# A change to a kernel

A Trainium2 kernel in raw Bass. Each change is traced through the code before it is run; then its result is given, and at the end why.

## The inputs

The reference program's inputs, by name, type and shape:

~~~text
x: float32 [50000, 128]
src: int32 [25000]
dst: int32 [25000]
edge_attr_64: float32 [25000, 64]
L0_gnn_W: float32 [128, 128]
L0_gnn_b: float32 [128]
L1_gnn_w1: float32 [320, 128]
L1_gnn_b1: float32 [128]
L1_gnn_w2: float32 [128, 128]
L1_gnn_b2: float32 [128]
L1_gnn_wg: float32 [320, 128]
L1_gnn_bg: float32 [128]
L1_gnn_wu: float32 [256, 128]
L1_gnn_bu: float32 [128]
~~~

## The kernel

This version passes the check below. Parts that the changes do not touch are left out, as marked.

~~~python
import numpy as np
import concourse.bass as bass
from concourse import mybir
from contextlib import ExitStack
F32, I32, F16, BF16 = mybir.dt.float32, mybir.dt.int32, mybir.dt.float16, mybir.dt.bfloat16
ALU, ACT = mybir.AluOpType, mybir.ActivationFunctionType
def gnn_kernel(nc, x, src, dst, edge_attr, W, b, w1, b1, w2, b2, wg, bg, wu, bu, out):
    P = 128
    N, D = x.shape
    E = src.shape[0]
    DE = edge_attr.shape[1]
    K = P - 2
    GT = 4
    T_REAL = -(-E // K)
    T = -(-T_REAL // (2 * GT)) * 2 * GT
    G = T // GT
    STEPS = G // 2
    R = 5
    RSTEPS = G // R
    assert RSTEPS * R == G
    SLOTS = T * P
    LAST_ROWS = E - (T_REAL - 1) * K
    NODE_GROUP = GT * P
    NG = -(-N // NODE_GROUP)
    NG_LAST_P = (N - (NG - 1) * NODE_GROUP) // GT
    PAIRS = NG // 2
    assert NG % 2 == 0 and 2 * STEPS == PAIRS + 1 and (N - (NG - 1) * NODE_GROUP) % GT == 0
    HI = -(-N // P)
    HC = -(-HI // P)
    NO_KEY = 65535.0
    SKIP = 70000.0
    FAR = 1.0e6
    EPS = 1e-5
    C1_TILES = T_REAL - P
    def dram(name, shape, dt):
        return nc.dram_tensor(name, shape, dt, kind="Internal").ap()
# ... lines 37 to 41 left out
    def slots_of(tab, g):
        return tab[bass.ds(g * (GT * P), GT * P), :].rearrange("(t s) d -> s t d", s=P)
    def nodes_of(tab, g, base=0, parts=P):
        return tab[bass.ds(g * NODE_GROUP + base, parts * GT), :].rearrange("(p j) d -> p (j d)", j=GT)
    ctx = ExitStack()
    with ctx:
        def sb(name, shape, dt=F32):
            return ctx.enter_context(nc.sbuf_tensor(name, shape, dt))
        def sem(name):
            return ctx.enter_context(nc.semaphore(name))
        bank = [ctx.enter_context(nc.psum_tensor(f"bank{i}", [P, 512], F32)) for i in range(8)]
        ident = sb("ident", [P, P])
        before = sb("before", [P, P])
# ... lines 55 to 71 left out
        plain_h = sb("plain_h", [P, D])
# ... lines 73 to 76 left out
        QK, QS, QD, QB, QF, QL = range(6)
# ... lines 78 to 105 left out
        s_prefill, s_pe0, s_act0 = (sem(n) for n in ("s_prefill", "s_pe0", "s_act0"))
# ... lines 107 to 112 left out
        room = sb("room", [P, 38 * GT * D])
        taken = [0, 0]
        def view(area, slots, *shape):
            lo = taken[area]
            taken[area] += slots
            assert taken[area] <= 38
            v_ = room[:, lo * GT * D:(lo + slots) * GT * D]
            if shape[0] == "rows":
                return v_.rearrange("p (u e) -> p u e", u=slots)
            if shape[0] == "tiles":
                return v_.rearrange("p (t d) -> p t d", d=D)
            return v_.rearrange("p (u t d) -> p u t d", u=slots, t=GT)
# ... lines 125 to 130 left out
        PT = 2 * GT
        ACT_TILES = 6
        nx, nz, nx1, nh, nz2, nout = ([view(0, 2, "tiles") for _ in range(2)] for _ in range(6))
# ... lines 134 to 136 left out
            def __init__(self, name, n):
                self.st = sb(name + "_st", [P, n, 6])
                self.tmp = sb(name + "_tmp", [P, 4, n])
                self.mean, self.var, self.mhalf, self.rstd = (sb(name + t, [P, n]) for t in ("_mean", "_var", "_mhalf", "_rstd"))
# ... lines 141 to 143 left out
        sN = {n: sem("n_" + n) for n in ("z1", "st1", "norm", "x1", "T", "Tev", "O", "h", "z2", "out", "out_v")}
        sN_x, sN_x1st, sN_outst = ([sem(f"n_{n}_{q}") for q in range(2)] for n in ("x", "x1st", "outst"))
# ... lines 146 to 150 left out
        AT = (0, 1, 0, 1, 2)
# ... lines 152 to 171 left out
        def steps(eng, body, count=STEPS):
            body(0)
            with eng.Fori(1, count - 1) as s:
                body(s)
            body(count - 1)
        assert STEPS % 2 == 1 and PAIRS == 2 * STEPS - 1
        HALF = STEPS // 2
        def steps_h(eng, body):
            body(0, 0, 0)
            body(1, 0, 1)
            body(2, 1, 0)
            with eng.Fori(1, HALF) as i:
                body(i * 2 + 1, i, 1)
                body(i * 2 + 2, i + 1, 0)
        def turns_a(j, q):
            return j - HALF - (1 - q)
        def steps_a(eng, body, start=0):
            for s in range(start, 5):
                body(s, (s + STEPS) // 2, (s + STEPS) % 2)
            with eng.Fori(2, HALF - 1) as i:
                body(i * 2 + 1, i + HALF + 1, 0)
                body(i * 2 + 2, i + HALF + 1, 1)
            body(STEPS - 2, 2 * HALF, 0)
            body(STEPS - 1, 2 * HALF, 1)
        def first(s):
            return isinstance(s, int) and s == 0
        def before_pair(k, n):
            return isinstance(k, int) and k < n
        def free(eng, semaphore, g, back):
            if not (isinstance(g, int) and g < back):
                eng.wait_ge(semaphore, g - back + 1)
        def back3(u):
            return next(d for d in range(1, R + 1) if AT[(u - d) % R] == AT[u])
        class Chain:
            def __init__(self, eng, semaphore, share=0):
                self.eng, self.semaphore, self.share, self.base, self.used = eng, semaphore, share, 0, 0
            def begin(self, s):
                self.base, self.used = s * self.share, 0
            def link(self, ins, beside=None, n=0):
                self.used += 1
                ins.then_inc(self.semaphore, 1)
                if beside is not None:
                    beside(n)
                self.eng.wait_ge(self.semaphore, self.base + self.used)
            def end(self):
                assert self.used <= self.share, self.used
                if self.used < self.share:
                    self.eng.sem_inc(self.semaphore, self.share - self.used)
        def inv_sqrt(chain, y, v_, mhalf, tmp, beside=None, n=0):
            nc.vector.tensor_scalar(mhalf, v_, -0.5, None, ALU.mult)
            chain.link(nc.vector.tensor_scalar(y.bitcast(I32), v_.bitcast(I32), -0.5, float(0x5F3759DF), ALU.mult, ALU.add), beside, n)
            for i in range(3):
                chain.link(nc.vector.tensor_tensor(tmp, y, y, ALU.mult), beside, n + 3 * i + 1)
                chain.link(nc.vector.tensor_tensor(tmp, tmp, mhalf, ALU.mult), beside, n + 3 * i + 2)
                chain.link(nc.vector.scalar_tensor_tensor(y, tmp, 1.5, y, ALU.add, ALU.mult), beside, n + 3 * i + 3)
        @block.vector
        def _(v):
# ... lines 229 to 258 left out
            nc.vector.tensor_tensor(rows[:, QB, :, 1:K], key[:, :, 1:K], key[:, :, 0:K - 1], ALU.not_equal)
            nc.vector.tensor_tensor(run_last[:, :, K - 1:K], key[:, :, K - 1:K], next_f[:, :].unsqueeze(2), ALU.not_equal)
            link(nc.vector.tensor_tensor(run_last[:, :, 0:K - 1], key[:, :, 0:K - 1], key[:, :, 1:K], ALU.not_equal))
            nc.vector.tensor_tensor(scan_in[:, :, :], rows[:, QB, :, 0:K], edge_f[:, :, :], ALU.mult)
            link(nc.vector.scalar_tensor_tensor(scan_in2[:, :, :], edge_f[:, :, :], 1.0 - FAR, run_last[:, :, :], ALU.add, ALU.mult))
            link(nc.vector.tensor_scalar(scan_in2[:, :, :], scan_in2[:, :, :], FAR, None, ALU.add))
            for c in range(2):
                nc.vector.tensor_tensor_scan(scan_lo[:, c, :], scan_in[:, c, :], scan_in[:, c, :], 0.0, ALU.max, ALU.max)
                nc.vector.tensor_tensor_scan(scan_hi[:, c, ::-1], scan_in2[:, c, ::-1], scan_in2[:, c, ::-1], FAR, ALU.min, ALU.min)
                nc.vector.tensor_scalar(rows[:, QF, c, 0:K], key[:, c, 0:K], key[:, c, 0:1], None, ALU.is_equal)
                nc.vector.tensor_scalar(rows[:, QL, c, 0:K], key[:, c, 0:K], key[:, c, K - 1:K], None, ALU.is_equal)
            nc.vector.tensor_tensor(tile_flags[:, :, 0:1], key[:, :, 0:1], prev_f[:, :].unsqueeze(2), ALU.is_equal)
            link(nc.vector.tensor_tensor(tile_flags[:, :, 1:2], key[:, :, 0:1], key[:, :, K - 1:K], ALU.is_equal))
            mark["scans"] = prep.used
# ... lines 273 to 286 left out
            for c in range(2):
                nc.vector.tensor_scalar(scan_lo[:, c, :], scan_lo[:, c, :], run_carry[:, 0, c:c + 1], None, ALU.max)
                ins = nc.vector.tensor_scalar(scan_hi[:, c, :], scan_hi[:, c, :], run_carry[:, 1, c:c + 1], None, ALU.min)
            link(ins)
            nc.vector.memset(rows[:, QD, :, K:P], 0.5)
# ... lines 292 to 300 left out
            nc.vector.tensor_copy(idx_src[:, :], cols[:, QS, :])
            nc.vector.tensor_scalar(hi_i[:, :], ckey, 0.5 - P / 2, 1.0 / P, ALU.add, ALU.mult)
            nc.vector.reciprocal(weight1[:, :], cols[:, QD, :])
            nc.vector.tensor_scalar(tmp_c[:, :], cols[:, QD, :], 1.0, None, ALU.max)
            link(nc.vector.tensor_scalar(valid[:, :], ckey, NO_KEY, None, ALU.is_lt))
            mark["deg"] = prep.used
            nc.vector.tensor_tensor(idx_dst[:, :], ckey, valid[:, :], ALU.mult)
            nc.vector.tensor_tensor(cols[:, QB, :], cols[:, QB, :], valid[:, :], ALU.mult)
            nc.vector.tensor_copy(hi_f[:, :], hi_i[:, :])
            link(nc.vector.scalar_tensor_tensor(weight1[:, :], weight1[:, :], 0.5, valid[:, :], ALU.mult, ALU.mult))
            link(nc.vector.scalar_tensor_tensor(lo_f[:, :], hi_f[:, :], -float(P), ckey, ALU.mult, ALU.add))
            link(nc.vector.scalar_tensor_tensor(cols[:, QB, :], ckey, -SKIP, cols[:, QB, :], ALU.add, ALU.mult))
            nc.vector.tensor_scalar(idx_out[:, :], cols[:, QB, :], SKIP, None, ALU.add)
            inv_sqrt(prep, rdst[:, :], tmp_c[:, :], half_c[:, :], scr_c[:, :])
            link(nc.vector.tensor_tensor(rdst[:, :], rdst[:, :], valid[:, :], ALU.mult))
            mark["idx"] = prep.used
            v.wait_ge(s_load, 16 * 16)
            link(nc.vector.tensor_copy(bias_part[:, :, :], bias_in[:, :, :]))
            nc.vector.tensor_scalar(bias3[:, :, :], bias_part[:, :, :], third_m[:, 0:1], None, ALU.mult)
            link(nc.vector.tensor_tensor(bias_rest[:, :, :], bias_in[:, :, :], bias_part[:, :, :], ALU.subtract))
            for n in (1, 2):
                link(nc.vector.tensor_copy(bias_part[:, :, :], bias_rest[:, :, :]))
                for w in range(4):
                    nc.vector.scalar_tensor_tensor(bias3[:, w, :], bias_part[:, w, :], third_m[:, n:n + 1], bias3[:, w, :], ALU.mult, ALU.add)
                link(nc.vector.tensor_tensor(bias_rest[:, :, :], bias_rest[:, :, :], bias_part[:, :, :], ALU.subtract))
            v.wait_ge(s_wt, 1)
            link(nc.vector.tensor_copy(WT[:, :], bank[6][:, 0:P]))
            mark["weights"] = prep.used
            v.wait_ge(s_act0, 1)
            def sums(nm, lo, hi, beside=lambda i: None):
                tmp, st = nm.tmp, nm.st
                nc.vector.tensor_tensor(tmp[:, 0, lo:hi], st[:, lo:hi, 1], st[:, lo:hi, 4], ALU.add)
                nc.vector.tensor_tensor(tmp[:, 1, lo:hi], st[:, lo:hi, 1], st[:, lo:hi, 4], ALU.subtract)
                chain.link(nc.vector.tensor_tensor(tmp[:, 2, lo:hi], st[:, lo:hi, 2], st[:, lo:hi, 5], ALU.add), beside, 0)
                nc.vector.tensor_scalar(nm.mean[:, lo:hi], tmp[:, 0, lo:hi], 0.5, None, ALU.mult)
                chain.link(nc.vector.scalar_tensor_tensor(tmp[:, 3, lo:hi], tmp[:, 1, lo:hi], D / 4.0, tmp[:, 1, lo:hi], ALU.mult, ALU.mult), beside, 1)
                chain.link(nc.vector.tensor_tensor(tmp[:, 3, lo:hi], tmp[:, 3, lo:hi], tmp[:, 2, lo:hi], ALU.add), beside, 2)
                chain.link(nc.vector.tensor_scalar(nm.var[:, lo:hi], tmp[:, 3, lo:hi], 1.0 / D, EPS, ALU.mult, ALU.add), beside, 3)
                inv_sqrt(chain, nm.rstd[:, lo:hi], nm.var[:, lo:hi], nm.mhalf[:, lo:hi], tmp[:, 0, lo:hi], beside, 4)
            def stats(nm, at, z, n):
                for t in range(n):
                    ins = nc.vector.bn_stats(nm.st[:, at + t, :], z[:, t, :])
                return ins
            def normalize(nm, at, dest, z, n):
                for t in range(n):
                    ins = nc.vector.tensor_scalar(dest[:, t, :], z[:, t, :], nm.mean[:, at + t:at + t + 1],
                                                  nm.rstd[:, at + t:at + t + 1], ALU.subtract, ALU.mult)
                return ins
            def first_sum(j, q):
                k = j * 2 + q
                v.wait_ge(sN_x[q], 32 * (j + 1))
                if not before_pair(k, 2):
                    v.wait_ge(sN["x1"], 2 * (k - 1))
                nc.vector.tensor_tensor(nz[q], nx[q], plain_h[:, :].unsqueeze(1).to_broadcast([P, PT, D]),
                                        ALU.add).then_inc(sN["z1"], 1)
            def first_stat(k, q, t):
                if t == 0:
                    v.wait_ge(sN["z1"], k + 1)
                ins = nc.vector.bn_stats(norm_n.st[:, t, :], nz[q][:, t, :])
                if t == PT - 1:
                    ins.then_inc(sN["st1"], 1)
            def nodes(j, q, here=True, ahead=True, beside=lambda i: None, shared=False):
                k = j * 2 + q
                there = not before_pair(k, 2)
                if there:
                    v.wait_ge(sN["h"], 2 * (k - 1))
                    if not before_pair(k, 4):
                        v.wait_ge(sN["out"], k - 3)
                    if shared and not before_pair(k, STEPS + 2):
                        v.wait_ge(sN["out_v"], k - 1 - STEPS)
                    nc.vector.tensor_tensor(nz2[q], nx1[q], nh[q], ALU.add).then_inc(sN["z2"], 1)
                    v.wait_ge(sN["z2"], k - 1)
                    chain.link(stats(norm_n, PT, nz2[q], PT))
                if here:
                    v.wait_ge(sN["st1"], k + 1)
                lo, hi = 0 if here else PT, 2 * PT if there else PT
                if not before_pair(k, 2):
                    v.wait_ge(sN["x1"], 2 * (k - 1))
                if not before_pair(k, 4):
                    v.wait_ge(sN["out"], k - 3)
                if shared and not before_pair(k, STEPS + 1):
                    v.wait_ge(sN["out_v"], k - STEPS)
                def beside_sums(i):
                    if ahead:
                        if i == 3:
                            first_sum(j + q, 1 - q)
                        if 5 <= i < 5 + PT:
                            first_stat(k + 1, 1 - q, i - 5)
                    beside(i)
                norm_n.rstd = rstd_n[q]
                sums(norm_n, lo, hi, beside_sums)
                nc.vector.scalar_tensor_tensor(shift_n[q][:, lo:hi], norm_n.mean[:, lo:hi], -1.0, norm_n.rstd[:, lo:hi],
                                               ALU.mult, ALU.mult).then_inc(sN["norm"], 1)
                if shared:
                    v.wait_ge(sN_outst[q], 32 * (j - 1))
                    normalize(norm_n, PT + ACT_TILES, nout[q][:, ACT_TILES:PT, :], nz2[q][:, ACT_TILES:PT, :],
                              PT - ACT_TILES).then_inc(sN["out_v"], 1)
            for u in range(R):
                nc.vector.tensor_copy(ids_b[:, u, :], idx_dst[:, u * GT:(u + 1) * GT]).then_inc(sB["ids"], 1)
            def hot(s, u, t):
                g = s * 2 + u
                if t == 0 and not first(s):
                    v.wait_ge(s_hot_used, g - 1)
                at = g * GT + t
                nc.vector.tensor_scalar(hot_lo[:, u, t, :], iota_h[:, 0:P], lo_f[:, bass.ds(at, 1)], None, ALU.is_equal)
                ins = nc.vector.tensor_scalar(hot_hi[:, u, t, :], iota_h[:, :], hi_f[:, bass.ds(at, 1)], None, ALU.is_equal)
                if t == GT - 1:
                    ins.then_inc(s_hot, 1)
            chain = Chain(v, sem("s_chain_h"), share=16)
            def step_h(s, j, q):
                def beside(i):
                    if 1 <= i <= 2 * GT:
                        hot(s, (i - 1) // GT, (i - 1) % GT)
                chain.begin(s)
                nodes(j, q, True, True, beside)
                chain.end()
            first_sum(0, 0)
            for t in range(PT):
                first_stat(0, 0, t)
            steps_h(v, step_h)
            chain = Chain(v, sem("s_chain_a"), share=18)
            def edge_weights(s, turn_, q):
                for u in range(2):
                    g = s * 2 + u
                    slot = 2 * q + u
                    v.wait_ge(sA_tab[slot], 64 * (turn_ + 1))
                    free(v, sA["part"], g, 4)
                    nc.vector.tensor_copy(idx_x1[:, bass.ds(g * GT, GT)], tabs[:, slot, :, 1])
                    nc.vector.tensor_tensor(weight0[0:K, bass.ds(g * GT, GT)], tabs[0:K, slot, :, 0],
                                            rdst[0:K, bass.ds(g * GT, GT)], ALU.mult).then_inc(sA["w"], 1)
                for u in range(2):
                    g = s * 2 + u
                    v.wait_ge(sA["w"], g + 1)
                    nc.vector.tensor_tensor(flw[:, 2 * q + u, :, :], firstlast[:, bass.ds(g * GT, GT), :],
                                            weight0[:, bass.ds(g * GT, GT)].unsqueeze(2).to_broadcast([P, GT, 2]),
                                            ALU.mult).then_inc(sA["flw"], 1)
            def step_a(s, j, q):
                chain.begin(s)
                end = isinstance(s, int)
                nodes(j, q, not (end and s == STEPS - 1), not (end and s >= STEPS - 2), shared=True)
                if not (end and s < 2):
                    edge_weights(s - 2, turns_a(j, q) - 1, q)
                chain.end()
            step_a(0, HALF, 1)
            v.wait_ge(s_pe0, 4)
            link(nc.vector.tensor_copy(tab[:, 0, :], bank[7][:, 0:HI]))
            mark["counts"] = prep.used
            nc.vector.tensor_scalar(tab[:, 4, :], tab[:, 0, :], 1.0, None, ALU.max)
            link(nc.vector.tensor_scalar(tab[:, 7, :], node_i[:, :], float(SLOTS), None, ALU.add))
            inv_sqrt(prep, tab[:, 5, :], tab[:, 4, :], tab[:, 8, :], tab[:, 6, :])
            v.wait_ge(s_pe0, 5)
            link(nc.vector.tensor_copy(tab[:, 1, :], bank[6][:, 0:HI]))
            link(nc.vector.tensor_tensor_scan(tab[:, 2, :], ones[:, 0:HI], tab[:, 1, :], 0.0, ALU.mult, ALU.add))
            link(nc.vector.tensor_tensor(tab[:, 3, :], tab[:, 2, :], tab[:, 1, :], ALU.subtract))
            link(nc.vector.tensor_tensor(tab[:, 3, :], tab[:, 3, :], bank[5][:, 0:HI], ALU.add))
            link(nc.vector.tensor_scalar(tab_i[:, :], tab[:, 3, :], 0.5 - K / 2, 1.0 / K, ALU.add, ALU.mult))
            link(nc.vector.tensor_copy(tab[:, 6, :], tab_i[:, :]))
            link(nc.vector.scalar_tensor_tensor(tab[:, 3, :], tab[:, 6, :], float(P - K), tab[:, 3, :], ALU.mult, ALU.add))
            link(nc.vector.tensor_tensor(tab[:, 6, :], tab[:, 3, :], tab[:, 7, :], ALU.subtract))
            link(nc.vector.scalar_tensor_tensor(tab[:, 6, :], tab[:, 0, :], 0.0, tab[:, 6, :], ALU.is_gt, ALU.mult))
            link(nc.vector.tensor_tensor(tab[:, 6, :], tab[:, 6, :], tab[:, 7, :], ALU.add))
            mark["tab"] = prep.used
            v.wait_ge(s_pe0, 6)
# ... lines 464 to 471 left out
            chain.begin(STEPS)
            nodes(STEPS, 0, False, False, shared=True)
            edge_weights(STEPS - 2, HALF - 1, 0)
            edge_weights(STEPS - 1, HALF, 1)
            def select(S, keys, weights, s, u, s_key, s_used, s_out):
                g = s * R + u
                v.wait_ge(s_key[u], 16 * (s + 1))
                free(v, s_used, g, R)
                for t in range(GT):
                    at = g * GT + t
                    ins = nc.vector.tensor_scalar(S[:, u, t, :], keys[:, u, t * P:(t + 1) * P], cols[:, QK, bass.ds(at, 1)],
                                                  weights[:, bass.ds(at, 1)], ALU.is_equal, ALU.mult)
                ins.then_inc(s_out, 1)
            def take_ids_b(s, u):
                nc.vector.tensor_copy(ids_b[:, u, :], idx_dst[:, bass.ds((s * R + u) * GT, GT)]).then_inc(sB["ids"], 1)
            def take_ids_d(s, u):
                nc.vector.tensor_copy(ids_d[:, u, :], idx_out[:, bass.ds((s * R + u) * GT, GT)]).then_inc(sD["ids"], 1)
            def edge_layer(begin, early, late, after_residual, before_norm, keys, S, weights, xd, h, z, dest, sem_of, s_key, s_xd, xd_count, s_st, st_count, s_done):
                def residual(s, u):
                    g = s * R + u
                    v.wait_ge(s_xd[u], xd_count * (s + 1))
                    v.wait_ge(sem_of["h"], g + 1)
                    free(v, s_done, g, R)
                    nc.vector.tensor_tensor(z[:, u, :, :], xd[:, u, :, :], h[:, u, :, :], ALU.add).then_inc(sem_of["z"], 1)
                    after_residual(s, u)
                def statistics(s, u):
                    v.wait_ge(sem_of["z"], s * R + u + 1)
                    return stats(norm_e, u * GT, z[:, u, :, :], GT)
                def norms(s, u, count):
                    for w in range(u, u + count):
                        if not (isinstance(s, int) and s == 0):
                            v.wait_ge(s_st[w], st_count * s)
                        before_norm(s, w)
                        normalize(norm_e, w * GT, dest[:, w, :, :], z[:, w, :, :], GT).then_inc(s_done, 1)
                def step(s, batches=((0, R),), ahead=True):
                    chain.begin(s)
                    behind = not first(s)
                    for u in range(R):
                        if ahead:
                            select(S, keys, weights, s, u, s_key, sem_of["A"], sem_of["S"])
                        if not behind:
# ... lines 513 to 548 left out
            def next_ids_b(s, u):
                if not (isinstance(s, int) and s == RSTEPS - 1):
                    take_ids_b(s + 1, u)
            edge_layer(False, ((0, R),), ((0, 3), (3, R - 3)), next_ids_b, lambda s, u: None, *layer_b)
            def product_c(g, u, n):
                v.wait_ge(sC["M"], g + 1)
                if n is not None:
                    v.wait_ge(sC_st[u], 16 * n)
                nc.vector.tensor_tensor(cm[:, u, :, :], bank[5][:, :].rearrange("p (t d) -> p t d", t=GT),
                                        bias_in[:, B_B2, :].unsqueeze(1).to_broadcast([P, GT, D]), ALU.add).then_inc(sC["mb"], 1)
                v.wait_ge(sC["mb"], g + 1)
                v.wait_ge(sC["g"], g + 1)
                nc.vector.scalar_tensor_tensor(cm[:, u, :, :], cg[:, u, :, :], 1.0, cm[:, u, :, :], ALU.add, ALU.mult).then_inc(sC["m"], 1)
            def step_c(s):
                for u in range(2):
# ... lines 564 to 588 left out
        def _(act):
            def turn():
                act.sem_inc(s_act_turn, 1)
            act.wait_ge(s_load, 16 * 16)
            nc.scalar.activation(plain_h[:, :], bias_in[:, B_B, :], ACT.Tanh).then_inc(s_act0, 1)
            def keep_part(g, u, s_part, s_partev, b0):
                act.wait_ge(s_part, g + 1)
                turn()
                nc.scalar.activation(part[:, :, bass.ds(g * GT, GT)].rearrange("p a t -> p t a"),
                                     bank[b0 + u][:, 0:2 * GT].rearrange("p (t a) -> p t a", a=2), ACT.Copy).then_inc(s_partev, 1)
            def nodes(j, q, here=True, shared=False):
                k = j * 2 + q
                act.wait_ge(sN["norm"], k + 1)
                if here:
                    if not before_pair(k, 2):
                        act.wait_ge(sN_x1st[q], 32 * j)
                    turn()
                    for t in range(PT):
                        ins = nc.scalar.activation(nx1[q][:, t, :], nz[q][:, t, :], ACT.Identity, bias=shift_n[q][:, t:t + 1],
                                                   scale=rstd_n[q][:, t:t + 1])
                        if t % GT == GT - 1:
                            ins.then_inc(sN["x1"], 1)
                def keep_turned(w):
                    act.wait_ge(sN["T"], 2 * k + w + 1)
                    if not before_pair(k, 2):
                        act.wait_ge(sN["O"], 2 * k + w - 3)
                    nc.scalar.activation(nx1T[q][:, w, :], bank[w][:, :], ACT.Copy).then_inc(sN["Tev"], 1)
                def second_norm(lo, hi):
                    for t in range(lo, hi):
                        ins = nc.scalar.activation(nout[q][:, t, :], nz2[q][:, t, :], ACT.Identity,
                                                   bias=shift_n[q][:, PT + t:PT + t + 1], scale=rstd_n[q][:, PT + t:PT + t + 1])
                    return ins
                there = not before_pair(k, 2)
                if here:
                    keep_turned(0)
                if there:
                    if not before_pair(k, 4):
                        act.wait_ge(sN_outst[q], 32 * (j - 1))
                    turn()
                    second_norm(0, GT)
                if here:
                    keep_turned(1)
                if there:
                    second_norm(GT, ACT_TILES if shared else PT).then_inc(sN["out"], 1)
                if here:
                    if there:
                        act.wait_ge(sN["z2"], k - 1)
                    for w in range(2):
                        act.wait_ge(sN["O"], 2 * k + w + 1)
                        nc.scalar.activation(nh[q][:, w * GT:(w + 1) * GT, :].rearrange("p t d -> p (t d)"), bank[2 + w][:, :],
                                             ACT.Silu).then_inc(sN["h"], 1)
            steps_h(act, lambda s, j, q: nodes(j, q))
            def step_a(s, j, q):
                nodes(j, q, not (isinstance(s, int) and s == STEPS - 1), True)
                for u in range(2):
                    if not (isinstance(s, int) and s < 3):
                        keep_part(s * 2 - 6 + u, u, sA["part"], sA["partev"], 4)
# ... lines 646 to 649 left out
            def tanh_b(g, u):
                act.wait_ge(sB["O"], g + 1)
                free(act, sB["z"], g, R)
                nc.scalar.activation(bh[:, u, :, :].rearrange("p t d -> p (t d)"), bank[3 + AT[u]][:, :], ACT.Tanh).then_inc(sB["h"], 1)
            def step_b(s):
                for u in range(R):
                    g = s * R + u
                    act.wait_ge(sB["A"], g + 1)
                    free(act, sB["O"], g, back3(u))
                    nc.scalar.activation(baT[:, AT[u], :], bank[AT[u]][:, :], ACT.Copy).then_inc(sB["Aev"], 1)
                    if not (first(s) and u == 0):
                        tanh_b(g - 1, (u - 1) % R)
# ... lines 662 to 666 left out
            def gates_c(g, u):
                early = isinstance(g, int) and g < 2
                act.wait_ge(sC["H"], g + 1)
                if not early:
                    act.wait_ge(sC["M"], g - 1)
                nc.scalar.activation(chT[:, u, :], bank[3][:, :], ACT.Silu, bias=b1c[:, 0:1]).then_inc(sC["h"], 1)
                act.wait_ge(sC["G"], g + 1)
                if not early:
                    act.wait_ge(sC["m"], g - 1)
                nc.scalar.activation(cg[:, u, :, :].rearrange("p t d -> p (t d)"), bank[4][:, :], ACT.Tanh, scale=0.5).then_inc(sC["g"], 1)
            def step_c(s):
                for u in range(2):
                    g = s * 2 + u
                    act.wait_ge(sC["T"], g + 1)
                    if not first(s):
                        act.wait_ge(sC["G"], g - 1)
                    nc.scalar.activation(csT[:, u, :], bank[0][:, :], ACT.Copy).then_inc(sC["sT"], 1)
                    nc.scalar.activation(ceT[0:DE, u, :], bank[2][0:DE, :], ACT.Copy).then_inc(sC["eT"], 1)
                    if not (first(s) and u == 0):
                        gates_c(g - 1, 1 - u)
                    if not first(s):
                        keep_part(g - 2, u, sC["part"], sC["partev"], 6)
# ... lines 689 to 695 left out
            def silu_d(g, u):
                act.wait_ge(sD["O"], g + 1)
                free(act, sD["z"], g, R)
                nc.scalar.activation(dh[:, u, :, :].rearrange("p t d -> p (t d)"), bank[6 + u % 2][:, :], ACT.Silu).then_inc(sD["h"], 1)
            def step_d(s):
                for u in range(R):
                    g = s * R + u
                    free(act, sD["O"], g, back3(u))
                    act.wait_ge(sD["T"], g + 1)
                    nc.scalar.activation(dxT[:, AT[u], :], bank[3 + AT[u]][:, :], ACT.Copy).then_inc(sD["Tev"], 1)
                    act.wait_ge(sD["A"], g + 1)
                    nc.scalar.activation(daT[:, AT[u], :], bank[AT[u]][:, :], ACT.Copy).then_inc(sD["Aev"], 1)
                    if not (first(s) and u == 0):
                        silu_d(g - 1, (u - 1) % R)
# ... lines 710 to 715 left out
        def _(pe):
            mm = nc.tensor.matmul
            def transpose(dest, src_, parts=P):
                return nc.tensor.transpose(dest, src_, ident[0:parts, 0:parts])
# ... lines 720 to 729 left out
            for a in range(2):
                for c in range(2):
                    transpose(bank[2][:, 2 * a + c:2 * a + c + 1], line_ex[0:1, a, c * P:(c + 1) * P], 1)
            mm(bank[3][:, :], ones[0:1, 0:P], line[0:1, 2:4, :].rearrange("o a b -> o (a b)"), start=True, stop=True).then_inc(s_pe0, 1)
            pe.wait_ge(s_chain, mark["rows"])
            for n in range(6):
# ... lines 736 to 740 left out
            def bias_mm(dest, n):
                return mm(dest, onesb[:, :], bias3[:, n, :].unsqueeze(1).to_broadcast([P, GT, D]), start=True, stop=False)
            def tile_at(t):
                return slice(t * P, (t + 1) * P)
            def nodes(j, q):
                k = j * 2 + q
                for w in range(2):
                    pe.wait_ge(sN["x1"], 2 * k + w + 1)
                    if not before_pair(k, 1):
                        pe.wait_ge(sN["Tev"], 2 * k + w - 1)
                    for t in range(GT):
                        ins = transpose(bank[w][:, tile_at(t)], nx1[q][:, w * GT + t, :])
                    ins.then_inc(sN["T"], 1)
                for w in range(2):
                    pe.wait_ge(sN["Tev"], 2 * k + w + 1)
                    if not before_pair(k, 1):
                        pe.wait_ge(sN["h"], 2 * k + w - 1)
                    bias_mm(bank[2 + w][:, :], B_BU)
                    for t in range(GT):
                        ins = mm(bank[2 + w][:, tile_at(t)], nx1T[q][:, w, tile_at(t)], wux[:, :], start=False, stop=t == GT - 1)
                    ins.then_inc(sN["O"], 1)
            def step_h(s, j, q):
                for u in range(2):
                    pe.wait_ge(s_hot, s * 2 + u + 1)
                    for t in range(GT):
                        ins = mm(bank[7][:, 0:HI], hot_lo[0:K, u, t, :], hot_hi[0:K, u, t, :], start=False, stop=False)
                    ins.then_inc(s_hot_used, 1)
                nodes(j, q)
            steps_h(pe, step_h)
            mm(bank[7][:, 0:HI], zerosb[:, 0:P], zerosb[:, 0:HI], start=False, stop=True).then_inc(s_pe0, 1)
            pe.wait_ge(s_chain, mark["counts"])
            mm(bank[5][:, 0:HI], before[:, :], tab[:, 0, :], start=True, stop=True)
            mm(bank[6][:, 0:HI], ones[:, 0:P], tab[:, 0, :], start=True, stop=True).then_inc(s_pe0, 1)
            pe.wait_ge(s_chain, mark["tab"])
            for c in range(HC):
# ... lines 776 to 780 left out
            def parts_a(s, turn_, q):
                for u in range(2):
                    g = s * 2 + u
                    slot = 2 * q + u
                    pe.wait_ge(sA_xs[slot], 16 * (turn_ + 1))
                    pe.wait_ge(sA["flw"], g + 1)
                    if not first(s):
                        pe.wait_ge(sA["partev"], g - 1)
                    for t in range(GT):
                        ins = mm(bank[4 + u][:, 2 * t:2 * t + 2], axs[:, slot, t, :], flw[:, slot, t, :], start=t == 0, stop=t == GT - 1)
                    ins.then_inc(sA["part"], 1)
            def step_a(s, j, q):
                if not (isinstance(s, int) and s < 3):
                    parts_a(s - 3, turns_a(j, 1 - q) - (1 if q else 2), 1 - q)
                if not (isinstance(s, int) and s == STEPS - 1):
                    nodes(j, q)
# ... lines 797 to 800 left out
            def carry_mm(s_cpe):
                pe.wait_ge(s_cpe, 1)
                for a in range(2):
                    for c in range(2):
                        ins = transpose(bank[6][:, (2 * a + c) * P:(2 * a + c + 1) * P], carry[:, a, c * P:(c + 1) * P])
                ins.then_inc(s_cpe, 1)
            carry_mm(s_cpe0)
            def out_b(g, u):
                pe.wait_ge(sB["Aev"], g + 1)
                free(pe, sB["h"], g, back3(u))
                o = bank[3 + AT[u]]
                bias_mm(o[:, :], B_B)
                for t in range(GT):
                    ins = mm(o[:, tile_at(t)], baT[:, AT[u], tile_at(t)], WT[:, :], start=False, stop=t == GT - 1)
                ins.then_inc(sB["O"], 1)
            def step_b(s):
                for u in range(R):
                    g = s * R + u
                    pe.wait_ge(sB_xs[u], 16 * (s + 1))
                    pe.wait_ge(sB["S"], g + 1)
                    free(pe, sB["Aev"], g, back3(u))
                    for t in range(GT):
                        ins = mm(bank[AT[u]][:, tile_at(t)], bxs[:, u, t, :], bS[:, u, t, :], start=t == 0, stop=t == GT - 1)
                    ins.then_inc(sB["A"], 1)
                    if not (first(s) and u == 0):
                        out_b(g - 1, (u - 1) % R)
# ... lines 827 to 849 left out
            def part_c(g, u):
                pe.wait_ge(sC["m"], g + 1)
                pe.wait_ge(sC["cfl"], g + 1)
                if not (isinstance(g, int) and g < 2):
                    pe.wait_ge(sC["partev"], g - 1)
                for t in range(GT):
                    ins = mm(bank[6 + u][:, 2 * t:2 * t + 2], cm[:, u, t, :], cfl[:, u, t, :], start=t == 0, stop=t == GT - 1)
                ins.then_inc(sC["part"], 1)
            def messages_c(g, u):
# ... lines 859 to 864 left out
                mm(bank[3][:, :], w1d[:, :], cdT[:, u, :], start=False, stop=False)
                mm(bank[3][:, :], w1e[:, :], ceT[0:DE, u, :], start=False, stop=True).then_inc(sC["H"], 1)
                if later:
                    pe.wait_ge(sC["g"], g)
# ... lines 869 to 880 left out
            def step_c(s):
                for u in range(2):
                    g = s * 2 + u
                    transposes_c(s, u)
                    if not (first(s) and u == 0):
                        messages_c(g - 1, 1 - u)
# ... lines 887 to 895 left out
            def out_d(g, u):
                pe.wait_ge(sD["Tev"], g + 1)
                pe.wait_ge(sD["Aev"], g + 1)
                free(pe, sD["h"], g, 2 if u else 1)
                o = bank[6 + u % 2]
                bias_mm(o[:, :], B_BU)
                for t in range(GT):
                    mm(o[:, tile_at(t)], dxT[:, AT[u], tile_at(t)], wux[:, :], start=False, stop=False)
                    ins = mm(o[:, tile_at(t)], daT[:, AT[u], tile_at(t)], wua[:, :], start=False, stop=t == GT - 1)
                ins.then_inc(sD["O"], 1)
# ... lines 906 to 927 left out
        def _(sp):
# ... lines 929 to 935 left out
            with nc.allow_non_contiguous_dma(reason="one key per tile"):
                pairs = ((prev_i[1:P, 0:1], K - 1, P - 1), (prev_i[0:C1_TILES, 1:2], P * K - 1, C1_TILES),
                         (next_i[:, 0:1], K, P), (next_i[0:C1_TILES - 1, 1:2], (P + 1) * K, C1_TILES - 1))
                for tile, at, n in pairs:
                    sp.dma_start(tile, dst[at:at + (n - 1) * K + 1].unsqueeze(1)[::K, :]).then_inc(s_idx_ld, 16)
            sp.wait_ge(s_prefill, 2)
            for tile, ap in ((Wsb[:, :], W), (w1s[:, :], w1[0:D, :]), (w1d[:, :], w1[D:2 * D, :]), (w1e[:, :], w1[2 * D:, :]),
# ... lines 943 to 946 left out
            for n, ap in ((B_B, b), (B_B2, b2), (B_BG, bg), (B_BU, bu)):
                sp.dma_start(bias_in[:, n, :], ap.unsqueeze(0).to_broadcast([P, D])).then_inc(s_load, 16)
            sp.wait_ge(s_chain, mark["keys"])
            sp.dma_start(key_rows[0:P, :], rows[:, QK, 0, :]).then_inc(s_keys, 16)
            sp.dma_start(key_rows[P:T, :], rows[0:T - P, QK, 1, :]).then_inc(s_keys, 16)
            def load_nodes(j, q):
                for w in range(2):
                    g = (j * 2 + q) * 2 + w
                    parts = NG_LAST_P if isinstance(g, int) and g == NG - 1 else P
                    sp.dma_start(nx[q][0:parts, w * GT:(w + 1) * GT, :].rearrange("p j d -> p (j d)"),
                                 nodes_of(x, g, 0, parts)).then_inc(sN_x[q], 16)
            def store_nodes(j, q, tile, table, base, s_done, groups=(0, 1)):
                for w in groups:
                    g = (j * 2 + q) * 2 + w
                    parts = NG_LAST_P if isinstance(g, int) and g == NG - 1 else P
                    sp.dma_start(nodes_of(table, g, base, parts),
                                 tile[0:parts, w * GT:(w + 1) * GT, :].rearrange("p j d -> p (j d)")).then_inc(s_done, 16)
            def nodes(j, q, here=True, ahead=True, shared=False):
                k = j * 2 + q
                if ahead:
                    sp.wait_ge(sN["z1"], k + 1)
                    load_nodes(j + 1, q)
                if here:
                    sp.wait_ge(sN["x1"], 2 * (k + 1))
                    store_nodes(j, q, nx1[q], x1_tab, SLOTS, sN_x1st[q])
                if not before_pair(k, 2):
                    sp.wait_ge(sN["out"], k - 1)
                    store_nodes(j - 1, q, nout[q], out, 0, sN_outst[q], (0,))
                    if shared:
                        sp.wait_ge(sN["out_v"], k + 1 - STEPS)
                    store_nodes(j - 1, q, nout[q], out, 0, sN_outst[q], (1,))
            load_nodes(0, 0)
            load_nodes(0, 1)
            def step_h(s, j, q):
                for u in range(2):
                    slot = 2 * q + u
                    sp.wait_ge(sH_xs[slot], 64 * (j + 1))
                    sp.dma_start(slots_of(src_feat, s * 2 + u), xs[:, slot, :, :]).then_inc(sH_st[slot], 16)
                nodes(j, q)
# ... lines 986 to 995 left out
            def load_a(s, u, slot):
                free(sp, sA["part"], s * 2 + u, 4)
                sp.dma_start(axs[:, slot, :, :], slots_of(src_feat, s * 2 + u)).then_inc(sA_xs[slot], 16)
            def step_a(s, j, q):
                end = isinstance(s, int)
                if not (end and s < 1):
                    for u in range(2):
                        load_a(s - 1, u, 2 * (1 - q) + u)
                nodes(j, q, not (end and s == STEPS - 1), not (end and s >= STEPS - 3), True)
# ... lines 1005 to 1016 left out
            def load_keys_b(s, u):
                g = s * R + u
                free(sp, sB["S"], g, R)
                sp.dma_start(bkey[:, u, :], key_rows[bass.ds(g * GT, GT), :].rearrange("t s -> (t s)").unsqueeze(0)
                             .to_broadcast([P, GT * P])).then_inc(sB_key[u], 16)
            sp.wait_ge(s_keys, 32)
            for u in range(R):
# ... lines 1024 to 1030 left out
            def load_b(s, u):
                g = s * R + u
                if not first(s):
                    load_keys_b(s, u)
                free(sp, sB["A"], g, R)
                sp.dma_start(bxs[:, u, :, :], slots_of(src_feat, g)).then_inc(sB_xs[u], 16)
            def store_b(s, u):
                g = s * R + u
                sp.wait_ge(sB["x1"], g + 1)
                sp.dma_start(slots_of(x1_tab, g), bx1[:, u, :, :]).then_inc(sB_st[u], 16)
            def step_b(s):
                if not (isinstance(s, int) and s == RSTEPS - 1):
                    for u in range(R):
                        load_b(s + 1, u)
                if not first(s):
                    for u in range(R):
                        store_b(s - 1, u)
# ... lines 1048 to 1068 left out
            def store_c(g, u):
                sp.wait_ge(sC["m"], g + 1)
                sp.dma_start(slots_of(messages, g), cm[:, u, :, :]).then_inc(sC_st[u], 16)
            def step_c(s):
                for u in range(2):
                    if not (isinstance(s, int) and s == STEPS - 1):
                        load_c(s + 1, u)
                    if not (first(s) and u == 0):
                        store_c(s * 2 + u - 1, 1 - u)
            for u in range(2):
                load_c(0, u)
            def load_keys_d(s, u):
                g = s * R + u
                free(sp, sD["S"], g, R)
                sp.dma_start(dkey[:, u, :], key_rows[bass.ds(g * GT, GT), :].rearrange("t s -> (t s)").unsqueeze(0)
                             .to_broadcast([P, GT * P])).then_inc(sD_key[u], 16)
            def load_residual_d(s, u):
                g = s * R + u
                free(sp, sD["z"], g, R)
                sp.dma_start(dxd[:, u, :, :], slots_of(x1_tab, g)).then_inc(sD_xd[u], 16)
# ... lines 1089 to 1104 left out
            sp.wait_ge(s_cst1, 64)
            def load_d(s, u):
                g = s * R + u
                if not first(s):
                    load_keys_d(s, u)
                free(sp, sD["A"], g, R)
                sp.dma_start(dms[:, u, :, :], slots_of(messages, g)).then_inc(sD_ms[u], 16)
            for u in range(R):
                load_d(0, u)
            def step_d(s):
                for u in range(R):
                    load_d(s + 1, u)
                for u in range(R):
                    load_residual_d(s + 1, u)
            step_d(0)
            with sp.Fori(1, RSTEPS - 1) as s:
                step_d(s)
            for u in range(R):
                sp.wait_ge(sD_st[u], 64 * RSTEPS)
        @block.gpsimd
        def _(pool):
            nc.gpsimd.iota(iota_i[:, :], pattern=[[1, HI]], base=0, channel_multiplier=0)
            nc.gpsimd.iota(node_i[:, :], pattern=[[P, HI]], base=0, channel_multiplier=1)
            nc.gpsimd.iota(edge_i[:, :, :], pattern=[[P * K, 2], [1, K]], base=0, channel_multiplier=K)
            nc.gpsimd.memset(ones[:, :], 1.0).then_inc(s_mask0, 1)
            pool.wait_ge(s_mask0, 1)
            nc.gpsimd.affine_select(out=ident[:, :], in_=ones[:, 0:P], pattern=[[-1, P]], compare_op=ALU.is_equal,
                                    fill=0.0, base=0, channel_multiplier=1)
            nc.gpsimd.affine_select(out=third_m[:, :], in_=ones[:, 0:3], pattern=[[-1, 3]], compare_op=ALU.is_equal,
                                    fill=0.0, base=0, channel_multiplier=1)
            nc.gpsimd.affine_select(out=before[:, :], in_=ones[:, 0:P], pattern=[[1, P]], compare_op=ALU.is_gt,
                                    fill=0.0, base=0, channel_multiplier=-1).then_inc(s_consts, 1)
            def turn():
                pool.sem_inc(s_pool_turn, 1)
            def take_ids(ids, idx, s, u, s_ids, slot=None):
                g = s * 2 + u
                nc.gpsimd.tensor_copy(ids[:, u if slot is None else slot, :], idx[:, bass.ds(g * GT, GT)]).then_inc(s_ids, 1)
                pool.wait_ge(s_ids, g + 1)
                turn()
            def gather(dest, table, ids, u, t, s_done):
                nc.gpsimd.indirect_dma_start(dest, None, table, bass.IndirectOffsetOnAxis(ap=ids[:, u, t:t + 1], axis=0)
                                             ).then_inc(s_done, 16)
            pool.wait_ge(s_chain, mark["deg"])
            def step_h(s, j, q):
                for u in range(2):
                    slot = 2 * q + u
                    if not before_pair(s, 2):
                        pool.wait_ge(sH_st[slot], 16 * j)
                        turn()
                    take_ids(ids_h, idx_src, s, u, s_hids, slot)
                    for t in range(GT):
                        gather(xs[:, slot, t, :], x[:, :], ids_h, slot, t, sH_xs[slot])
            steps_h(pool, step_h)
            pool.wait_ge(s_tab, 32)
            def step_a(s, j, q):
                for u in range(2):
                    slot = 2 * q + u
                    if not before_pair(s, 2):
                        pool.wait_ge(sA["flw"], s * 2 + u - 3)
                        turn()
                    take_ids(ids_a, idx_src, s, u, sA["ids"], slot)
                    for t in range(GT):
                        gather(tabs[:, slot, t, :], node_tab[:, :], ids_a, slot, t, sA_tab[slot])
            steps_a(pool, step_a)
            for q in range(2):
                for u in range(2):
                    pool.wait_ge(sH_st[2 * q + u], 16 * (HALF + 1 - q))
            def step_b(s):
                for u in range(R):
                    if not first(s):
                        pool.wait_ge(sB["z"], s * R + u - R + 1)
                        turn()
                    pool.wait_ge(sB["ids"], s * R + u + 1)
                    turn()
                    for t in range(GT):
                        gather(bxd[:, u, t, :], x[:, :], ids_b, u, t, sB_xd[u])
            steps(pool, step_b, RSTEPS)
            for u in range(R):
                pool.wait_ge(sB_st[u], 16 * RSTEPS)
            for q in range(2):
                pool.wait_ge(sN_x1st[q], 32 * (STEPS - q))
            def step_c(s):
                for u in range(2):
                    if not first(s):
                        pool.wait_ge(sC["T"], s * 2 + u - 1)
                        turn()
                    take_ids(ids_c, idx_x1, s, u, sC["ids"])
                    for t in range(GT):
                        gather(cxs[:, u, t, :], x1_tab[:, :], ids_c, u, t, sC_xs[u])
            steps(pool, step_c)
            for q in range(2):
                pool.wait_ge(sN_outst[q], 32 * (STEPS - q))
            def step_d(s):
                for u in range(R):
                    pool.wait_ge(sD["ids"], s * R + u + 1)
                    turn()
                    pool.wait_ge(sD["out"], s * R + u + 1)
                    turn()
                    for t in range(GT):
                        nc.gpsimd.indirect_dma_start(out[:, :], bass.IndirectOffsetOnAxis(ap=ids_d[:, u, t:t + 1], axis=0),
                                                     dout[:, u, t, :], None, bounds_check=N - 1, oob_is_err=False
                                                     ).then_inc(sD_st[u], 16)
            steps(pool, step_d, RSTEPS)
_INS = ["x", "src", "dst", "edge_attr_64", "L0_gnn_W", "L0_gnn_b", "L1_gnn_w1", "L1_gnn_b1", "L1_gnn_w2", "L1_gnn_b2",
        "L1_gnn_wg", "L1_gnn_bg", "L1_gnn_wu", "L1_gnn_bu"]
def kernel(**inputs):
    import concourse.bacc as _bacc
    from concourse.bass_utils import run_bass_kernel_spmd as _run
    nc = _bacc.Bacc("TRN2", target_bir_lowering=False, num_devices=1)
    arrays, args = {}, []
    for name in _INS:
        a = np.ascontiguousarray(inputs[name])
        arrays[f"in_{name}_dram"] = a
        args.append(nc.dram_tensor(f"in_{name}_dram", a.shape, mybir.dt.from_np(a.dtype), kind="ExternalInput").ap())
    shape = inputs["x"].shape
    args.append(nc.dram_tensor("out_dram", shape, F32, kind="ExternalOutput").ap())
# ... lines 1221 to 1224 left out
~~~

## The check

Each version is built for the chip and then run in the instruction-level simulator with its race detector on. The run must end, and the outputs must be finite and agree with the reference within bounds. A version can fail by a data race, a semaphore race, a deadlock, NaN or inf, wrong values, a read of memory that it has not written, or a refusal by the build. The simulator fills memory that was never written with NaN and refuses most reads of bytes that still belong to an earlier tile.

## Change 1, to the kernel above

~~~diff
--- before.py
+++ after.py
@@ -359,7 +359,7 @@
                 ins = nc.vector.bn_stats(norm_n.st[:, t, :], nz[q][:, t, :])
                 if t == PT - 1:
                     ins.then_inc(sN["st1"], 1)
-            def nodes(j, q, here=True, ahead=True, beside=lambda i: None, shared=False):
+            def nodes(j, q, here=True, ahead=True, beside=lambda i: None, shared=False, adds=True):
                 k = j * 2 + q
                 there = not before_pair(k, 2)
                 if there:
@@ -382,7 +382,7 @@
                     v.wait_ge(sN["out_v"], k - STEPS)
                 def beside_sums(i):
                     if ahead:
-                        if i == 3:
+                        if i == 3 and adds:
                             first_sum(j + q, 1 - q)
                         if 5 <= i < 5 + PT:
                             first_stat(k + 1, 1 - q, i - 5)
@@ -412,7 +412,7 @@
                     if 1 <= i <= 2 * GT:
                         hot(s, (i - 1) // GT, (i - 1) % GT)
                 chain.begin(s)
-                nodes(j, q, True, True, beside)
+                nodes(j, q, True, True, beside, adds=False)
                 chain.end()
             first_sum(0, 0)
             for t in range(PT):
@@ -1144,6 +1144,8 @@
             def gather(dest, table, ids, u, t, s_done):
                 nc.gpsimd.indirect_dma_start(dest, None, table, bass.IndirectOffsetOnAxis(ap=ids[:, u, t:t + 1], axis=0)
                                              ).then_inc(s_done, 16)
+            pool.wait_ge(s_act0, 1)
+            turn()
             pool.wait_ge(s_chain, mark["deg"])
             def step_h(s, j, q):
                 for u in range(2):
@@ -1154,6 +1156,13 @@
                     take_ids(ids_h, idx_src, s, u, s_hids, slot)
                     for t in range(GT):
                         gather(xs[:, slot, t, :], x[:, :], ids_h, slot, t, sH_xs[slot])
+                    if u == 0:
+                        pool.wait_ge(sN_x[1 - q], 32 * (j + q + 1))
+                        if not before_pair(s, 1):
+                            pool.wait_ge(sN["x1"], 2 * s)
+                        turn()
+                        nc.gpsimd.tensor_tensor(nz[1 - q], nx[1 - q], plain_h[:, :].unsqueeze(1).to_broadcast([P, PT, D]),
+                                                ALU.add).then_inc(sN["z1"], 1)
             steps_h(pool, step_h)
             pool.wait_ge(s_tab, 32)
             def step_a(s, j, q):
~~~

### Trace

1. The diff, hunk by hunk.
   - Hunk 1: the vector `nodes` gains `adds=True`.
   - Hunk 2: `first_sum(j + q, 1 - q)` runs only if `adds`; the `first_stat` calls stay.
   - Hunk 3: the vector `step_h` passes `adds=False`.
   - Hunk 4: the pool waits `s_act0 >= 1`, then calls `turn()`, before its `mark["deg"]` wait.
   - Hunk 5: in the pool `step_h`, after the u == 0 gathers, come waits on `sN_x[1 - q]` and `sN["x1"]`, a `turn()`, and a GpSimd add of `nx[1 - q]` and `plain_h` into `nz[1 - q]`, which increments `sN["z1"]`.

2. Operands. `nx` and `nz` are views of `room`, an SBUF tensor, and `plain_h` is SBUF `[P, D]`. No PSUM operand appears, so the rule that GpSimd cannot reach PSUM is kept. Shapes are `[P, 8, D]` on all three, the last through a stride-0 middle dimension, as in the vector form. No space is added.

3. Which pair does each add produce?
   - s = 0 (j=0, q=0): writes `nz[1]`, pair 1.
   - s = 1 (j=0, q=1): writes `nz[0]`, pair 2, waits `sN_x[0] >= 64`.
   - s = 2 (j=1, q=0): writes `nz[1]`, pair 3, waits `sN_x[1] >= 64`.
   - Last, s = STEPS-1 (j=HALF, q=0): writes `nz[1]`, pair STEPS.

   The removed call had the same arguments. Pair 0 still comes from the vector's `first_sum(0, 0)`, and pair STEPS+1 from `step_a(0, HALF, 1)` with `adds` true. Every pair has exactly one producer.

4. Is `plain_h` written before the pool reads it? The tanh carries `.then_inc(s_act0, 1)`, and the new `pool.wait_ge(s_act0, 1)` precedes every add. That line closes the question.

5. Reuse of `nz[1 - q]` in a middle trip, s = 3 (j=1, q=1). The pool waits `x1 >= 6`, so pairs 0, 1 and 2 are normalized. The previous tenant of `nz[0]` is pair 2. Its bn_stats reads precede `norm`, which ScalarE waits on before its own reads. The original wait was `2 * (k - 1)` with k = s+1, also 6. At s = 0 there is no earlier pair in `nz[1]`, so the skip by `before_pair(s, 1)` is right for this buffer.

6. Cycle check. The pool's add in step s needs x1 from pair s-1. That needs vector `nodes` of s-1, whose `first_stat(s, ...)` waits `z1 >= s+1`, the pool's add of step s-1. The needed loads come from SP's `nodes` of s-1, which waits `z1 >= s` before `load_nodes(j + 1, q)`. Each dependence points to an earlier trip. At s = 0 the loads are the unconditional `load_nodes(0, 1)`. No cycle is found.

7. Count of `z1`. The vector gives 1, and the pool's steps 0..s give s+1, so the total is s+2. `first_stat(k + 1, ...)` waits k+2. The totals agree, but the semaphore now has increments from two engines. Are they ordered?

8. Later handovers first. For s >= 1 the pool waits `x1 >= 2 * s`. That comes after the vector's norm for pair 0, hence after its `first_sum(0, 0)`. At the other end, the vector's add for pair STEPS+1 comes after `first_stat(STEPS, ...)`, which waited `z1 >= STEPS+1`, the pool's last increment. Both places are ordered.

9. Step s = 0 is the remaining case. Before its increment the pool has waited for `s_act0 >= 1`, `s_chain >= mark["deg"]`, `s_hids >= 1` and `sN_x[1] >= 32`.
   - `mark["deg"]` is recorded well before the vector's idx chain, the bias splitting, the `s_wt` wait, `mark["weights"]` and the `ids_b` copies. `first_sum(0, 0)` follows all of them.
   - `sN_x[1]` comes from `load_nodes(0, 1)`, which SP issues without waiting for any sum.
   - `s_act0` comes from ScalarE after `s_load`.

   None of these implies that the vector has finished, or even begun, `first_sum(0, 0)`. In the reverse direction, the vector's first sum waits only `sN_x[0] >= 32` beyond its own prior work. The two increments of `z1`, 0→1 and 1→2, are therefore unordered.

10. Which waits can either increment meet? In `first_stat(0, 0, 0)` the vector executes `v.wait_ge(sN["z1"], 1)` to make sure `nz[0]` is written before bn_stats reads it. The pool's increment for `nz[1]` can satisfy it. The Trainium skill's VectorE page says the DRAIN does not make a same-engine read-after-write safe, so this wait mattered.

11. SP is the second waiter. In `nodes(0, 0)` it executes `sp.wait_ge(sN["z1"], k + 1)`, value 1, then `load_nodes(1, 0)`, which overwrites `nx[0]`. Do SP's preceding waits help? `sH_xs[0] >= 64` and `sH_xs[1] >= 64` come from pool gathers of step 0, which do not depend on `first_sum(0, 0)`. The slot 1 gathers are issued after the pool's add, and so favour the pool's increment being present. If the vector is still in its bias or `WT` preparation, SP reloads `nx[0]` with pair 2 before pair 0 has been added. The data hazard is a consequence of the ambiguous threshold.

12. Could the pool's write to `nz[1]` right after `mark["deg"]` also meet preparation data in `room`? The area views at lines 125 to 130 and 134 to 136 are left out, so that stays undecided. The pool's `turn()` after the waits does not wait on the vector and so supplies no missing order.

13. Weighing. Arithmetic, shapes, totals and steady-state reuse hold. The fault is at start-up: `z1 >= 1` was meant for the vector's pair 0, yet the pool's pair 1 increment can meet it. This is a missing order between increments on every schedule. The races on `nx[0]` and `nz[0]` follow from it only on some timings and rank second. The forecast is a semaphore race on `n_z1` in the first trip.

Verdict before the run: it fails with a semaphore race (chance of passing: 6 in 100).

### Result

The version failed with a data race.

~~~text
RaceCondition: Single-core race (core 0)
READ(room) without proper synchronization with prior op WRITE(room) that updates n_x_0 to 48, but this READ only waited on n_x_0 >= 32. The prior op is SDMA packets on HWDGE queue of SP (qSPDynamicHW) engines 0,1,2,3,4,5,6,7,8,9,10,11,12,13,14,15 (#34 on engine 0).
Prior Instruction I-6060 :  SP DMACopy wait:S[n_z1]>=1 out=[dt.float32@room_set+2048:[[19456, 128], [1, 512]]] in=[dt.float32@in_x_dram_set+262144:[[512, 128], [1, 512]]] queue=qSPDynamicHW mode=Copy oob_is_err=True cce_op=AluOpType.bypass single_packet=False ant_dge_precooked=True  update:S[n_x_0]+=16
Current Instruction I-207 : DVE TensorTensor wait:S[n_x_0]>=32 out=[dt.float32@room_set+4096:[[19456, 128], [1, 1024]]] in=[dt.float32@room_set+2048:[[19456, 128], [1, 1024]], dt.float32@plain_h_set:[[128, 128], [0, 8], [1, 128]]] op=AluOpType.add  update:S[n_z1]++1
~~~

## Trying a fix

Steps 9 and 11 found this: the pool's pair 1 increment met SP's S[n_z1]>=1, so I-6060 reloaded nx[0], taking n_x_0 from 32 to 48, unordered with I-207, the vector's first_sum(0, 0). The pool's first add must wait for that sum.

~~~diff
--- before.py
+++ after.py
@@ -1159,5 +1159,7 @@
                     if u == 0:
                         pool.wait_ge(sN_x[1 - q], 32 * (j + q + 1))
-                        if not before_pair(s, 1):
+                        if before_pair(s, 1):
+                            pool.wait_ge(sN["z1"], 1)
+                        else:
                             pool.wait_ge(sN["x1"], 2 * s)
                         turn()
~~~

Only first_sum(0, 0) can now make z1 reach 1; the pool's increment follows it, so both waits for 1 are sound and the reload of nx[0] follows its read. The vector's preparation and first sum need no pool gather or add, so no cycle appears. Later trips keep their x1 wait and counts. The wait also puts the write of nz[1] behind the vector's preparation. A second hidden fault in the left-out lines is the remaining risk. Chance of passing: 86 in 100.

The patched version passed the check.

The run bears out that ordering the pool's first add after `first_sum(0, 0)` removes the race; the patched version was not run on a chip. It cures the fault. Given up is the freedom of the pool's first add, and of the slot 1 gathers behind it, to run during the vector's preparation. The same wait before the pool's `step_h` would also serve, but would hold back slot 0's gathers. The forecast that this preparation needs no pool gather or add rests partly on left-out lines.

## Why change 1 failed

A threshold on a count proves only what every way of reaching it implies; this follows from the code. Before the change the vector made every increment of `z1` in program order, so the first one stood for pair 0. With a second engine, that meaning needs the pool's first increment to come after the vector's first one or after each wait for 1. On a chip the early load could give pair 0 the rows of pair 2 (not run), since the vector first finishes the bias and `WT` work.

The trace in hindsight. Step 13 went wrong, in the ranking only. It put the ambiguous count first as missing its order "on every schedule" and the race on `nx[0]` second as following "only on some timings".

That distinction was assumed. The access is as unordered as the increments: `first_sum` waits `sN_x[q], 32 * (j + 1)`, which a later load's increment satisfies too. The vector also reaches the call only after the bias splitting, `s_wt` and the `ids_b` copies, while none of SP's printed waits ahead of the reload in its first `step_h` any longer proves the end of that work, since the pool's increment can meet its wait on `z1`. Step 9 had already listed that lateness, so the conflict on `room` deserved first place.

The second hazard, step 10's `first_stat(0, 0, 0)` passing on the pool's increment, stands by the code but is not named by the message. The patched version lacks it, since the pool's first increment now comes after the vector's own. Of the deciding steps, 3, 9 and 11 hold.

To carry over. When part of a series of increments moves to another engine, check at each handover between the engines, here the start-up trip, what each threshold that the moved increments can meet now proves. Where a wrong increment can release an overwrite and no other wait orders the accesses, weigh the resulting memory conflict as no less certain than the ambiguous count.
